# A change to a kernel

A Trainium2 kernel in Tile. Each change is traced through the code before it is run; then its result is given, and at the end why.

## The inputs

From the reference program:

~~~python
kernel_name = 'mk_seq_preln_d2_jaxref_r8_b5bab5'
~~~

The reference program's inputs, by name, type and shape:

~~~text
L0_attn_seq: float32 [2, 1024, 128]
L0_attn_ln_g: float32 [128]
L0_attn_ln_b: float32 [128]
L0_attn_in_proj_w: float32 [512, 128]
L0_attn_conv_w: float32 [256, 4]
L0_attn_conv_b: float32 [256]
L0_attn_x_proj_w: float32 [40, 256]
L0_attn_dt_proj_w: float32 [256, 8]
L0_attn_dt_proj_b: float32 [256]
L0_attn_A_log: float32 [256, 16]
L0_attn_D: float32 [256]
L0_attn_out_proj_w: float32 [128, 256]
L0_attn_res_scale: float32 []
L0_ffn_gate_W: float32 [128, 8]
L0_ffn_gate_b: float32 [8]
L0_ffn_W1: float32 [8, 128, 256]
L0_ffn_b1: float32 [8, 256]
L0_ffn_W2: float32 [8, 256, 128]
L0_ffn_b2: float32 [8, 128]
L0_ffn_ln_gamma: float32 [128]
L0_ffn_ln_beta: float32 [128]
L1_attn_Wq: float32 [6, 128, 128]
L1_attn_Wk: float32 [6, 128, 128]
L1_attn_bq: float32 [6, 128]
L1_attn_bk: float32 [6, 128]
L1_attn_ln1_w: float32 [6, 128]
L1_attn_ln1_b: float32 [6, 128]
L1_attn_ln2_w: float32 [6, 128]
L1_attn_ln2_b: float32 [6, 128]
L1_attn_ln3_w: float32 [6, 128]
L1_attn_ln3_b: float32 [6, 128]
L1_attn_W1: float32 [6, 512, 128]
L1_attn_b1: float32 [6, 512]
L1_attn_W2: float32 [6, 128, 512]
L1_attn_b2: float32 [6, 128]
L1_ffn_w_gate: float32 [352, 128]
L1_ffn_w_up: float32 [352, 128]
L1_ffn_w_down: float32 [128, 352]
~~~

## The kernel

This version passes the check below. Parts that the changes do not touch are left out, as marked.

~~~python
from contextlib import ExitStack
import concourse.bass as bass
import concourse.tile as tile
from concourse import mybir
from concourse.masks import make_identity
F32 = mybir.dt.float32
BF16 = mybir.dt.bfloat16
AF = mybir.ActivationFunctionType
ALU = mybir.AluOpType
AX = mybir.AxisListType
PSUM = bass.MemoryType.PSUM
P = 128
EPS = 1e-5
B, L, D = 2, 1024, 128
NT = B * L // P
TB = L // P
# ... lines 17 to 20 left out
NE, HE = 8, 256
NL, NH, DH, FF = 6, 16, 8, 512
DECAY = 16.0
FI = 352
BLK = 16
class Ctx:
    def __init__(self, tc, const):
        self.tc, self.nc = tc, tc.nc
        nc = self.nc
        self.ident = const.tile([P, P], F32, name="ident")
# ... lines 31 to 37 left out
def norm_stats(c, pool, src, n, who):
    nc = c.nc
    st = pool.tile([P, n, 6], F32, tag="ln_st", name=f"st_{who}")
    mv = pool.tile([P, n, 2], F32, tag="ln_mv", name=f"mv_{who}")
# ... lines 42 to 45 left out
    v = pool.tile([P, n], F32, tag="ln_v", name=f"v_{who}")
    nc.vector.tensor_scalar(v, mv[:, :, 1], EPS, None, ALU.add)
    y = pool.tile([P, n], F32, tag="ln_y", name=f"y_{who}")
    nc.scalar.activation(y, v, AF.Ln, bias=c.zero)
    nc.scalar.activation(y, y, AF.Exp, bias=c.zero, scale=-0.5)
# ... lines 51 to 54 left out
    r = pool.tile([P, n], F32, tag="ln_r", name=f"r_{who}")
    nc.vector.tensor_mul(r, y, w)
    return mv, r
def norm(c, pool, dst, src, n, who):
    mv, r = norm_stats(c, pool, src, n, who)
    for t in range(n):
        c.nc.vector.tensor_scalar(
            dst[:, t, :], src[:, t, :], mv[:, t, 0:1], r[:, t : t + 1], ALU.subtract, ALU.mult
        )
def norm_affine(c, pool, dst, src, n, gain, shift, who):
    mv, r = norm_stats(c, pool, src, n, who)
# ... lines 66 to 74 left out
def transposed(c, psum, dst, src, n, who):
    nc = c.nc
    for q in range(0, n, 4):
        m = min(4, n - q)
        ps = psum.tile([P, 512], F32, tag="ps", name=f"tp_{who}_{q}")
        for t in range(m):
            nc.tensor.transpose(ps[:, t * P : (t + 1) * P], src[:, q + t, :], c.ident)
        nc.scalar.copy(dst[:, q * P : (q + m) * P], ps[:, : m * P])
def mamba(c, x, w):
    nc, tc = c.nc, c.tc
    NCT = DI // P
    with ExitStack() as ctx:
        wp = ctx.enter_context(tc.tile_pool(name="a_w", bufs=1))
        small = ctx.enter_context(tc.tile_pool(name="a_small", bufs=2))
        big = ctx.enter_context(tc.tile_pool(name="a_big", bufs=1))
        loop = ctx.enter_context(tc.tile_pool(name="a_loop", bufs=2))
        psum = ctx.enter_context(tc.tile_pool(name="a_ps", bufs=2, space=PSUM))
# ... lines 92 to 119 left out
        ps = psum.tile([P, 512], F32, tag="ps", name="ps_xpw")
# ... lines 121 to 127 left out
        ps = psum.tile([P, 512], F32, tag="ps", name="ps_dtw")
# ... lines 129 to 136 left out
        nc.scalar.activation(na, alog, AF.Exp, bias=c.zero)
# ... lines 138 to 144 left out
        for b in range(B):
# ... lines 146 to 151 left out
            for q in range(0, TB, 4):
                ps = psum.tile([P, 512], F32, tag="ps", name=f"ps_xn_{b}_{q}")
                for t in range(4):
                    nc.tensor.transpose(ps[:, t * P : (t + 1) * P], xn[:, q + t, :], c.ident)
                nc.vector.tensor_scalar(
                    xnT[b][:, q * P : (q + 4) * P], ps, lng, lnb, ALU.mult, ALU.add
                )
        xc, zs = [], []
        for b in range(B):
            xp = big.tile([P, NCT, L + KC - 1], F32, tag="xp", name=f"xp_{b}")
            nc.gpsimd.memset(xp[:, :, : KC - 1], 0.0)
            z = big.tile([P, NCT, L], F32, tag="zs", bufs=2, name=f"zs_{b}")
            for k in range(2 * NCT):
                for h in range(L // 512):
                    ps = psum.tile([P, 512], F32, tag="ps", name=f"ps_in_{b}_{k}_{h}")
# ... lines 167 to 173 left out
                    if k < NCT:
                        nc.scalar.copy(
                            xp[:, k, KC - 1 + h * 512 : KC - 1 + (h + 1) * 512], ps
                        )
                    else:
                        nc.scalar.activation(
                            z[:, k - NCT, h * 512 : (h + 1) * 512], ps, AF.Silu, bias=c.zero
                        )
            zs.append(z)
            xs = big.tile([P, NCT, L], F32, tag="xc", bufs=2, name=f"xc_{b}")
            for k in range(NCT):
                a = loop.tile([P, L], F32, tag="yc", name=f"cv_{b}_{k}")
                nc.vector.tensor_scalar(
                    a, xp[:, k, 0:L], cw[:, k, 0:1], cb[:, k, :], ALU.mult, ALU.add
                )
                for j in range(1, KC):
                    nc.vector.scalar_tensor_tensor(
                        a, xp[:, k, j : j + L], cw[:, k, j : j + 1], a, ALU.mult, ALU.add
                    )
                nc.scalar.activation(xs[:, k, :], a, AF.Silu, bias=c.zero)
            xc.append(xs)
        c.exp_ln_tables()
        bc, dt, dtx, y = [], [], [], []
        for b in range(B):
            dtr = big.tile([DTR, L], F32, tag="dtr", name=f"dtr_{b}")
            bcs = big.tile([2 * NS, L], F32, tag="bc", bufs=2, name=f"bc_{b}")
            for h in range(L // 512):
                hs = slice(h * 512, (h + 1) * 512)
                for dst, lo, hi in ((dtr, 0, DTR), (bcs, DTR, nx)):
                    ps = psum.tile([P, 512], F32, tag="ps", name=f"ps_x_{b}_{h}_{lo}")
                    for k in range(NCT):
                        nc.tensor.matmul(
                            ps[: hi - lo, :],
                            xpT[:, k, lo:hi],
                            xc[b][:, k, hs],
# ... lines 209 to 211 left out
                    nc.scalar.copy(dst[:, hs], ps[: hi - lo, :])
            bc.append(bcs)
            d = big.tile([P, NCT, L], F32, tag="dt", bufs=2, name=f"dt_{b}")
            for k in range(NCT):
                for h in range(L // 512):
                    hs = slice(h * 512, (h + 1) * 512)
                    ps = psum.tile([P, 512], F32, tag="ps", name=f"ps_dt_{b}_{k}_{h}")
                    nc.tensor.matmul(
                        ps, dtwT[:, k * P : (k + 1) * P], dtr[:, hs], start=True, stop=True
                    )
                    u = loop.tile([P, 512], F32, tag="sp_u", name=f"u_{b}_{k}_{h}")
                    nc.scalar.activation(u, ps, AF.Abs, bias=dtb[:, k, :])
                    nc.scalar.activation(u, u, AF.Exp, bias=c.zero, scale=-1.0)
                    ww = loop.tile([P, 512], F32, tag="sp_w", name=f"w_{b}_{k}_{h}")
                    nc.vector.tensor_scalar(ww, u, 1.0, None, ALU.add)
                    lg = loop.tile([P, 512], F32, tag="sp_l", name=f"l_{b}_{k}_{h}")
                    nc.scalar.activation(lg, ww, AF.Ln, bias=c.zero)
                    nc.vector.scalar_tensor_tensor(
                        ww, ww, -1.0, u, ALU.add, ALU.subtract
                    )
                    nc.vector.tensor_sub(lg, lg, ww)
                    nc.vector.tensor_scalar(u, ps, dtb[:, k, :], 0.0, ALU.add, ALU.max)
                    nc.vector.tensor_add(d[:, k, hs], lg, u)
            dt.append(d)
            dx = big.tile([P, NCT, L], F32, tag="dtx", bufs=2, name=f"dtx_{b}")
            nc.gpsimd.tensor_mul(dx, d, xc[b])
            dtx.append(dx)
            for k in range(NCT):
                nc.vector.tensor_scalar(
                    xc[b][:, k, :], xc[b][:, k, :], dskip[:, k, :], None, ALU.mult
                )
            y.append(xc[b])
        for b in range(B):
            for j in range(NS):
                both = []
                for o in (j, NS + j):
                    ps = psbc.tile([P, L], F32, tag="bc", name=f"ps_bc_{b}_{o}")
                    for h in range(L // 512):
                        hs = slice(h * 512, (h + 1) * 512)
                        nc.tensor.matmul(
                            ps[:, hs], sel[:, o, :], bc[b][:, hs], start=True, stop=True
                        )
                    both.append(ps)
                for k in range(NCT):
                    da = loop.tile([P, L], F32, tag="da", name=f"da_{b}_{j}_{k}")
                    nc.scalar.activation(
                        da, dt[b][:, k, :], AF.Exp, bias=c.zero, scale=na[:, k, j : j + 1]
                    )
                    db = loop.tile([P, L], F32, tag="db", name=f"db_{b}_{j}_{k}")
                    nc.vector.tensor_mul(db, dtx[b][:, k, :], both[0])
                    hh = loop.tile([P, L], F32, tag="hh", name=f"hh_{b}_{j}_{k}")
                    nc.vector.tensor_tensor_scan(hh, da, db, 0.0, ALU.mult, ALU.add)
                    yc = loop.tile([P, L], F32, tag="yc", name=f"yc_{b}_{j}_{k}")
                    nc.vector.tensor_mul(yc, hh, both[1])
# ... lines 266 to 268 left out
            for q in range(0, TB, 4):
                ps = psum.tile([P, 512], F32, tag="ps", name=f"ps_o_{b}_{q}")
# ... lines 271 to 279 left out
                t0 = b * TB + q
                nc.vector.scalar_tensor_tensor(
# ... lines 282 to 285 left out
                    ALU.mult,
                    ALU.add,
                )
def load_moe(c, wp, w):
    nc = c.nc
    t = {}
    t["w1"] = wp.tile([P, NE, HE], F32, name="m_w1")
    nc.gpsimd.dma_start(t["w1"], w["W1"].rearrange("e d h -> d e h"))
    t["w2"] = wp.tile([P, NE, HE // P, D], F32, name="m_w2")
    nc.gpsimd.dma_start(t["w2"], w["W2"].rearrange("e (c p) d -> p e c d", p=P))
    return t
def moe(c, x, w, t):
    nc, tc = c.nc, c.tc
    NHC = HE // P
    with ExitStack() as ctx:
        wp = ctx.enter_context(tc.tile_pool(name="b_w", bufs=1))
        small = ctx.enter_context(tc.tile_pool(name="b_small", bufs=2))
        big = ctx.enter_context(tc.tile_pool(name="b_big", bufs=1))
        loop = ctx.enter_context(tc.tile_pool(name="b_loop", bufs=3))
        psum = ctx.enter_context(tc.tile_pool(name="b_ps", bufs=2, space=PSUM))
        psh = ctx.enter_context(tc.tile_pool(name="b_psh", bufs=2, space=PSUM))
        pso = ctx.enter_context(tc.tile_pool(name="b_pso", bufs=2, space=PSUM))
# ... lines 308 to 312 left out
        nc.sync.dma_start(b1n, w["b1"].rearrange("e (c p) -> (e c) p", p=P))
# ... lines 314 to 319 left out
        for i in range(NT):
            nc.sync.dma_start(b2d[i * NE : (i + 1) * NE, i, :], w["b2"])
        b1 = wp.tile([P, NE * NHC], F32, name="b1")
        ps = psum.tile([P, 512], F32, tag="ps", name="ps_b1")
        nc.tensor.transpose(ps[:, : NE * NHC], b1n, c.ident[: NE * NHC, : NE * NHC])
        nc.scalar.copy(b1, ps[:, : NE * NHC])
        first = wp.tile([P, NE, NE], F32, name="first")
        nc.gpsimd.memset(first, 1.0)
        nc.gpsimd.affine_select(
            out=first,
            in_=first,
# ... lines 331 to 337 left out
        for q in range(0, NT, 4):
            norm(c, small, u[:, q : q + 4, :], x[:, q : q + 4, :], 4, f"b0_{q}")
        uT = big.tile([P, NT * P], F32, name="uT")
        transposed(c, psum, uT, u, NT, "u")
        ps = psum.tile([P, 512], F32, tag="ps", name="ps_gate")
# ... lines 343 to 347 left out
        nc.vector.tensor_add(
            g,
            ps[:, : NT * NE].rearrange("p (t e) -> p t e", e=NE),
            gb.unsqueeze(1).to_broadcast([P, NT, NE]),
# ... lines 352 to 354 left out
        nc.vector.tensor_sub(g, g, gm.unsqueeze(2).to_broadcast([P, NT, NE]))
        nc.scalar.activation(g, g, AF.Exp, bias=c.zero)
        nc.vector.tensor_reduce(gm, g, AX.X, ALU.add)
        nc.vector.reciprocal(gm, gm)
        nc.vector.tensor_mul(g, g, gm.unsqueeze(2).to_broadcast([P, NT, NE]))
        shape = [P, NT, NE, NE]
        of_f = g.unsqueeze(2).to_broadcast(shape)
        of_e = g.unsqueeze(3).to_broadcast(shape)
        before = big.tile(shape, F32, name="before")
        nc.vector.tensor_tensor(before, of_f, of_e, ALU.is_equal)
        nc.vector.tensor_mul(
            before.rearrange("p t e f -> p t (e f)"),
            before.rearrange("p t e f -> p t (e f)"),
            first.rearrange("p e f -> p (e f)").unsqueeze(1).to_broadcast([P, NT, NE * NE]),
        )
        more = big.tile(shape, F32, name="more")
# ... lines 371 to 373 left out
        nc.vector.tensor_reduce(rank, before, AX.X, ALU.add)
        hot, val = [], []
        for i in range(2):
            o = big.tile([P, NT, NE], F32, name=f"hot_{i}")
            nc.vector.tensor_scalar(o, rank, float(i), None, ALU.is_equal)
# ... lines 379 to 381 left out
            nc.vector.tensor_reduce(v, hv, AX.X, ALU.add)
            hot.append(o)
            val.append(v)
        eo = [big.tile([P, NT, D], F32, name=f"eo_{i}") for i in range(2)]
        inT = [uT, big.tile([P, NT * P], F32, name="boostT")]
        for i in range(2):
            ps = psum.tile([P, 512], F32, tag="ps", name=f"ps_hot_{i}")
            nc.tensor.transpose(ps[:, :P], hot[i].rearrange("p t e -> p (t e)"), c.ident)
            hotT = loop.tile([P, P], F32, tag="hotT", name=f"hotT_{i}")
            nc.scalar.copy(hotT, ps[:, :P])
            for q in range(0, NT, 4):
                ps = psum.tile([P, 512], F32, tag="ps", name=f"ps_b2_{i}_{q}")
# ... lines 394 to 400 left out
                nc.scalar.copy(eo[i][:, q : q + 4, :].rearrange("p t d -> p (t d)"), ps)
            for q in range(0, NT, 4):
                if i == 1:
                    bo = loop.tile([P, 4, D], F32, tag="bo", name=f"bo_{q}")
                    nc.vector.scalar_tensor_tensor(
                        bo, eo[0][:, q : q + 4, :], 0.5, u[:, q : q + 4, :], ALU.mult, ALU.add
                    )
                    transposed(c, psum, inT[1][:, q * P : (q + 4) * P], bo, 4, f"bo_{q}")
                for e in range(NE):
                    hT = loop.tile([P, NHC, 512], F32, tag="hT", name=f"hT_{i}_{q}_{e}")
                    ph = psh.tile([P, NHC, 512], F32, tag="ph", name=f"ph_{i}_{q}_{e}")
                    for k in range(NHC):
                        nc.tensor.matmul(
                            ph[:, k, :],
                            t["w1"][:, e, k * P : (k + 1) * P],
                            inT[i][:, q * P : (q + 4) * P],
                            start=True,
                            stop=True,
                        )
                        nc.scalar.activation(
                            hT[:, k, :],
                            ph[:, k, :],
                            AF.Relu,
                            bias=b1[:, e * NHC + k : e * NHC + k + 1],
                        )
                    po = pso.tile([P, 4, D], F32, tag="po", name=f"po_{i}_{q}_{e}")
                    for m in range(4):
                        for k in range(NHC):
                            nc.tensor.matmul(
                                po[:, m, :],
                                hT[:, k, m * P : (m + 1) * P],
                                t["w2"][:, e, k, :],
                                start=k == 0,
                                stop=k == NHC - 1,
                            )
                    for m in range(4):
                        nc.vector.scalar_tensor_tensor(
                            eo[i][:, q + m, :],
                            po[:, m, :],
                            hot[i][:, q + m, e : e + 1],
                            eo[i][:, q + m, :],
                            ALU.mult,
                            ALU.add,
                        )
        for q in range(0, NT, 4):
            for m in range(q, q + 4):
                for i in range(2):
                    nc.vector.scalar_tensor_tensor(
                        u[:, m, :], eo[i][:, m, :], val[i][:, m : m + 1], u[:, m, :],
                        ALU.mult, ALU.add,
                    )
            o = loop.tile([P, 4, D], F32, tag="bo", name=f"fo_{q}")
            norm_affine(c, small, o, u[:, q : q + 4, :], 4, gam, bet, f"b1_{q}")
            nc.gpsimd.tensor_add(x[:, q : q + 4, :], o, x[:, q : q + 4, :])
def load_encoder(c, wp, w):
    nc = c.nc
    t = {}
    for k, n in (("b1", NL * FF // P), ("bq", NL), ("bk", NL)):
        t[k] = wp.tile([n, P], F32, name=f"e_{k}n")
# ... lines 460 to 472 stand in the diff
        nc, tc = self.nc, self.tc
        pool = lambda name, bufs, **kw: ctx.enter_context(tc.tile_pool(name=name, bufs=bufs, **kw))
        self.wp = pool("c_w", 1)
        self.wl = pool("c_wl", 2)
        self.small = pool("c_small", 3)
        self.act = pool("c_act", 2)
        self.parts = pool("c_parts", 1)
        self.ep = pool("c_e", 13)
        self.kp = pool("c_k", 5)
        self.qp = pool("c_q", 2)
        self.loop = pool("c_loop", 2)
        self.dram = pool("c_dram", 2, space=bass.MemoryType.DRAM)
        self.pss = pool("c_pss", 3, space=PSUM)
        self.psa = pool("c_psa", 1, space=PSUM)
        self.scale = float(DH) ** -0.5
        wp = self.wp
        nrel = 2 * L - P
        self.rel = wp.tile([P, nrel], F32, name="rel")
        nc.gpsimd.iota(
            self.rel,
            pattern=[[-1, nrel]],
            base=L - P,
            channel_multiplier=1,
            allow_small_or_imprecise_dtypes=True,
# ... lines 497 to 523 stand in the diff
        raw["w1"] = wl.tile([P, FF // P, D], F32, tag="e_W1", bufs=1, name=f"e_W1_{l}")
# ... lines 525 to 634 stand in the diff
        qk = self.qk[b]
        n = len(qk["qt"])
        q = self.qp.tile([self.ROWS, NH, 2 * P], BF16, tag="q", name=f"q_{qk['who']}_{n}")
        for r in range(9):
# ... lines 639 to 645 stand in the diff
    def load_keys(self, b):
# ... lines 647 to 725 stand in the diff
        m, hh = divmod(s, NH)
        qk = a["qk"]
        if hh == 0:
            for k in ("nm", "z"):
                a[k, m] = self.small.tile([P, NH], F32, tag=k, name=f"{k}_{a['who']}_{m}")
            if m % 2 == 0 and m + 2 < TB:
                self.load_queries(a["b"])
        if m == 0 and hh % self.GH == 0 and hh // self.GH + 2 < NH // self.GH:
            self.load_keys(a["b"])
        sc = self.psum(f"sc_{a['who']}_{s}")
        q = qk["qt"][m // 2][:, hh, (m % 2) * P : (m % 2 + 1) * P]
        for i in range(L // 512):
            ss = slice(i * 512, (i + 1) * 512)
            nc.tensor.matmul(
                sc[:, ss], q, qk["kt"][hh // self.GH][:, hh % self.GH, ss], start=True, stop=True
            )
        nc.vector.tensor_reduce(a["nm", m][:, hh : hh + 1], sc, AX.X, ALU.max, negate=True)
        a["sc", s] = sc
    def exponentials(self, a, s):
        m, hh = divmod(s, NH)
        e = self.ep.tile([P, L], F32, tag="e", name=f"e_{a['who']}_{s}")
        self.nc.scalar.activation(
            e,
            a.pop(("sc", s)),
            AF.Exp,
            bias=a["nm", m][:, hh : hh + 1],
# ... lines 752 to 775 stand in the diff
            a["acc", m] = [
                self.psa.tile([P, 4, P], F32, tag=f"acc{k}", name=f"acc_{a['who']}_{m}_{k}")
                for k in range(2)
            ]
        half, two = divmod(i, 2)
        for j in (2 * two, 2 * two + 1):
            e = a["e", s + j]
            if half:
                del a["e", s + j]
# ... lines 785 to 791 stand in the diff
                    start=hh + j == 0 and n == 0,
# ... lines 793 to 877 stand in the diff
def encoder(c, x, w, t):
    with ExitStack() as ctx:
        e = Encoder(c, ctx, x, w, t)
        with c.tc.manual_schedule(
            engines={
                mybir.EngineType.PE,
                mybir.EngineType.DVE,
                mybir.EngineType.Activation,
                mybir.EngineType.Pool,
            }
        ):
            e.run()
def fp4(c, pool, dst, src, n, who):
    nc = c.nc
    rows = src.shape[0]
    cols = n * BLK
    blocks = "p (n k) -> p n k"
    am = pool.tile([P, n], F32, tag=f"q_am{n}", name=f"am_{who}")[:rows]
    nc.vector.tensor_reduce(
        am, src.rearrange(blocks, k=BLK), AX.X, ALU.max, apply_absolute_value=True
    )
    sc = pool.tile([P, n], F32, tag=f"q_sc{n}", name=f"sc_{who}")[:rows]
    nc.vector.tensor_scalar(sc, am, 1.0 / 6.0, 1e-12, ALU.mult, ALU.max)
    nc.vector.reciprocal(am, sc)
    sg = pool.tile([P, cols], F32, tag=f"q_sg{n}", name=f"sg_{who}")[:rows]
    nc.scalar.activation(sg, src, AF.Sign, bias=c.zero[:rows])
    a = pool.tile([P, cols], F32, tag=f"q_a{n}", name=f"a_{who}")[:rows]
    nc.scalar.activation(a, src, AF.Abs, bias=c.zero[:rows])
    nc.gpsimd.tensor_mul(
        a.rearrange(blocks, k=BLK),
        a.rearrange(blocks, k=BLK),
        am.unsqueeze(2).to_broadcast([rows, n, BLK]),
    )
    q = pool.tile([P, cols], F32, tag=f"q_q{n}", name=f"q_{who}")[:rows]
    nc.vector.tensor_scalar(q, a, 5.0, 2.0, ALU.is_gt, ALU.mult)
    for mid in (3.5, 2.5):
        nc.vector.scalar_tensor_tensor(q, a, mid, q, ALU.is_gt, ALU.add)
    nc.vector.tensor_scalar(q, q, 2.0, None, ALU.mult)
    for mid in (1.75, 1.25, 0.75, 0.25):
        nc.vector.scalar_tensor_tensor(q, a, mid, q, ALU.is_gt, ALU.add)
    nc.vector.scalar_tensor_tensor(q, q, 0.5, sg, ALU.mult, ALU.mult)
    nc.gpsimd.tensor_mul(
        dst.rearrange(blocks, k=BLK),
        q.rearrange(blocks, k=BLK),
        sc.unsqueeze(2).to_broadcast([rows, n, BLK]),
# ... lines 923 to 933 left out
def fp4_ffn(c, x, out, t):
    nc, tc = c.nc, c.tc
    chunks = [(0, P), (P, P), (2 * P, FI - 2 * P)]
    with ExitStack() as ctx:
        wp = ctx.enter_context(tc.tile_pool(name="d_w", bufs=1))
        small = ctx.enter_context(tc.tile_pool(name="d_small", bufs=3))
        loop = ctx.enter_context(tc.tile_pool(name="d_loop", bufs=3))
        psum = ctx.enter_context(tc.tile_pool(name="d_ps", bufs=3, space=PSUM))
        psg = ctx.enter_context(tc.tile_pool(name="d_psg", bufs=2, space=PSUM))
        wT = {}
        for k in ("w_gate", "w_up"):
            wT[k] = wp.tile([P, FI], F32, name=f"f_{k}T")
            ps = psum.tile([P, 512], F32, tag="ps", name=f"ps_{k}")
            for i, (at, m) in enumerate(chunks):
                wq = loop.tile([P, D], F32, tag="wq", name=f"wq_{k}_{i}")
                fp4(c, small, wq[:m], t[k][:m, i, :], D // BLK, f"{k}_{i}")
                nc.tensor.transpose(ps[:, at : at + m], wq[:m], c.ident[:m, :m])
            nc.scalar.copy(wT[k], ps[:, :FI])
        wd = wp.tile([P, FI], F32, name="f_wd")
        fp4(c, small, wd, t["w_down"], FI // BLK, "w_down")
        wdT = wp.tile([P, 3, D], F32, name="f_wdT")
        ps = psum.tile([P, 512], F32, tag="ps", name="ps_wd")
        for i, (at, m) in enumerate(chunks):
            nc.tensor.transpose(ps[:m, i * D : (i + 1) * D], wd[:, at : at + m], c.ident)
            nc.scalar.copy(wdT[:m, i, :], ps[:m, i * D : (i + 1) * D])
        uqT = wp.tile([P, NT * P], F32, name="f_uqT")
        for q in range(0, NT, 4):
            u = loop.tile([P, 4, D], F32, tag="u", name=f"u_{q}")
            norm(c, small, u, x[:, q : q + 4, :], 4, f"d0_{q}")
            uq = loop.tile([P, 4, D], F32, tag="uq", name=f"uq_{q}")
            fp4(
                c,
                small,
# ... lines 967 to 971 left out
            transposed(c, psum, uqT[:, q * P : (q + 4) * P], uq, 4, f"uq_{q}")
        for m in range(NT):
# ... lines 974 to 978 left out
            hg = loop.tile([P, FI], F32, tag="hg", name=f"hg_{m}")
            nc.scalar.activation(hg, pg[:, :FI], AF.Silu, bias=c.zero)
            nc.vector.tensor_mul(hg, hg, pu[:, :FI])
            hq = loop.tile([P, FI], F32, tag="hq", name=f"hq_{m}")
            fp4(c, small, hq, hg, FI // BLK, f"h_{m}")
            ps = psum.tile([P, 512], F32, tag="ps", name=f"ps_hq_{m}")
            for i, (at, k) in enumerate(chunks):
                nc.tensor.transpose(ps[:k, i * P : (i + 1) * P], hq[:, at : at + k], c.ident)
            hqT = loop.tile([P, 3, P], F32, tag="hqT", name=f"hqT_{m}")
            nc.scalar.copy(hqT[:, 0:2, :].rearrange("p c t -> p (c t)"), ps[:, : 2 * P])
            k = chunks[2][1]
            nc.scalar.copy(hqT[:k, 2, :], ps[:k, 2 * P : 3 * P])
            po = psum.tile([P, 512], F32, tag="ps", name=f"po_{m}")
            for i, (at, k) in enumerate(chunks):
                nc.tensor.matmul(po[:, :D], hqT[:k, i, :], wdT[:k, i, :], start=i == 0, stop=i == 2)
            o = loop.tile([P, D], F32, tag="o", name=f"o_{m}")
            nc.vector.tensor_add(o, po[:, :D], x[:, m, :])
            nc.sync.dma_start(out[m * P : (m + 1) * P, :], o)
def part(w, prefix):
    return {k[len(prefix) :]: v for k, v in w.items() if k.startswith(prefix)}
def program(tc, w, out):
    with ExitStack() as ctx:
        const = ctx.enter_context(tc.tile_pool(name="const", bufs=1))
        xs = ctx.enter_context(tc.tile_pool(name="x", bufs=1))
# ... lines 1003 to 1008 left out
        with tc.tile_pool(name="w_moe", bufs=1) as wp:
            tm = load_moe(c, wp, part(w, "L0_ffn_"))
            mamba(c, x, part(w, "L0_attn_"))
            moe(c, x, part(w, "L0_ffn_"), tm)
        with tc.tile_pool(name="w_enc", bufs=1) as wp:
            te = load_encoder(c, wp, part(w, "L1_attn_"))
            encoder(c, x, part(w, "L1_attn_"), te)
        with tc.tile_pool(name="w_fp4", bufs=1) as wp:
            tf = load_fp4(c, wp, part(w, "L1_ffn_"))
# ... lines 1018 to 1028 left out
def kernel(**inputs):
    import numpy as np
    import concourse.bacc as bacc
    from concourse.bass_utils import run_bass_kernel_spmd
    nc = bacc.Bacc("TRN2", target_bir_lowering=False, num_devices=1)
    arrays, w = {}, {}
    for name in _INS:
        a = np.ascontiguousarray(inputs[name])
        arrays[f"in_{name}"] = a
        w[name] = nc.dram_tensor(
            f"in_{name}", a.shape, mybir.dt.from_np(a.dtype), kind="ExternalInput"
        ).ap()
    out = nc.dram_tensor("out", (B, L, D), F32, kind="ExternalOutput").ap()
# ... lines 1042 to 1045 left out
~~~

## The check

Each version is built for the chip and then run in the instruction-level simulator with its race detector on. The run must end, and the outputs must be finite and agree with the reference within bounds. A version can fail by a data race, a semaphore race, a deadlock, NaN or inf, wrong values, a read of memory that it has not written, or a refusal by the build. The simulator fills memory that was never written with NaN and refuses most reads of bytes that still belong to an earlier tile. Tile gives a tile its slot at its first write; tiles of one tag take their slots in the order in which the code first writes them, while other ready work may be reordered; a deadlock over slots is found when the kernel is built. The race detector takes semaphore waits and drains, with what follows from them, as order. Queue order serves between TensorE's matmuls and transposes, except in the row-tile case below; on another engine it does not order a compute instruction's write after an earlier compute instruction's read, whatever the distance. It also counts as data races, when nothing orders them, two engines on one PSUM bank and 32-partition quadrant, reads included; two matmuls from different row tiles of one tiling mode into one bank and quadrant; and two Pool instructions in which different Q7 cores both read or both write the same 16 partitions, the cores being counted from each operand's start partition. A wait on an engine's compute instruction covers its earlier compute instructions. Most reads of SBUF or PSUM bytes last written under another tensor's name are refused, padding included.

## Change 1, to the kernel above

~~~diff
--- before.py
+++ after.py
@@ -460,13 +460,15 @@
         nc.gpsimd.dma_start(t[k], w[k].rearrange("l (c p) -> (l c) p", p=P))
     return t
 LNS = ("ln1_w", "ln1_b", "ln2_w", "ln2_b", "ln3_w", "ln3_b", "b2")
+HOLD, WAIT = "hold", "wait"
 class Encoder:
     NPART = 3
-    LAG = 10
-    PIECES = 72
     ROWS = 9 * DH
     GH = 4
     GT = 4
+    LAG = 10
+    TH = TB // 2
+    HL = L // 2
     def __init__(self, c, ctx, x, w, t):
         self.c, self.nc, self.tc = c, c.nc, c.tc
         self.x, self.w, self.t = x, w, t
@@ -497,27 +499,30 @@
         )
         nc.scalar.activation(self.rel, self.rel, AF.Abs, bias=c.zero)
         nc.scalar.activation(self.rel, self.rel, AF.Exp, bias=c.zero, scale=-1.0 / DECAY)
-        nc.vector.tensor_scalar(self.rel, self.rel, float(NH), None, ALU.mult)
         self.cols = {}
         for k in ("b1", "bq", "bk"):
             n = t[k].shape[0]
+            src = t[k]
+            if k != "b1":
+                src = wp.tile([n, DH, NH], F32, name=f"e_{k}o")
+                nc.gpsimd.tensor_copy(src, t[k].rearrange("l (h d) -> l d h", d=DH))
+                src = src.rearrange("l d h -> l (d h)")
             ps = self.psum(f"ps_e_{k}")
-            nc.tensor.transpose(ps[:, :n], t[k], c.ident[:n, :n])
+            nc.tensor.transpose(ps[:, :n], src, c.ident[:n, :n])
             self.cols[k] = wp.tile([P, n], F32, name=f"e_{k}")
             nc.scalar.mul(self.cols[k], ps[:, :n], self.scale if k == "bq" else 1.0)
         self.eps = wp.tile([P, 1], F32, name="eps")
         nc.gpsimd.memset(self.eps, EPS)
         self.weights = {}
         self.h = [None] * B
+        self.hn = [None] * B
         self.r = [None] * B
         self.qk = [None] * B
     def psum(self, name):
         return self.pss.tile([P, L], F32, tag="sc", name=name)
     def layer(self, l):
-        if l in self.weights:
-            return self.weights[l]
         nc, w, wl = self.nc, self.w, self.wl
-        raw = {}
+        raw, t = {}, {}
         raw["wqk"] = wl.tile([P, 2, D], F32, tag="e_Wqk", bufs=1, name=f"e_Wqk_{l}")
         for i, k in enumerate(("Wq", "Wk")):
             nc.sync.dma_start(raw["wqk"][:, i, :], w[k][l])
@@ -525,110 +530,132 @@
         nc.sync.dma_start(raw["w1"], w["W1"][l].rearrange("(c p) i -> p c i", p=P))
         raw["w2"] = wl.tile([P, FF // P, P], F32, tag="e_W2", bufs=1, name=f"e_W2_{l}")
         nc.sync.dma_start(raw["w2"], w["W2"][l].rearrange("o (c p) -> o c p", p=P))
-        t = {}
         for k in LNS:
             t[k] = wl.tile([P, D], F32, tag=f"e_{k}", name=f"e_{k}_{l}")
             nc.sync.dma_start(t[k], w[k][l].partition_broadcast(P))
+        for _ in range(8):
+            yield WAIT
         for k, r in raw.items():
             n = r.shape[1]
             t[k] = wl.tile([P, n * P], F32, tag=f"{k}T", name=f"{k}T_{l}")
             ps = self.psum(f"ps_{k}_{l}")
             for i in range(n):
                 nc.tensor.transpose(ps[:, i * P : (i + 1) * P], r[:, i, :], self.c.ident)
-            nc.scalar.copy(t[k], ps[:, : n * P])
+            yield HOLD
+            if k == "wqk":
+                nc.scalar.copy(
+                    t[k].rearrange("p (i d h) -> p i h d", i=n, d=DH),
+                    ps[:, : n * P].rearrange("p (i h d) -> p i h d", i=n, d=DH),
+                )
+            else:
+                nc.scalar.copy(t[k], ps[:, : n * P])
+            yield
         self.weights[l] = t
-        return t
     def hidden(self, b, who):
         h = self.act.tile([P, TB, D + 1], F32, tag=f"x{b}", name=f"h_{who}")
         self.nc.gpsimd.memset(h[:, :, D : D + 1], 1.0)
         return h
     def transposed(self, src, who):
+        n = src.shape[1]
         ps = self.psum(f"tp_{who}")
-        for t in range(TB):
-            self.nc.tensor.transpose(ps[:, t * P : (t + 1) * P], src[:, t, :D], self.c.ident)
-        dst = self.act.tile([P, L], F32, tag="hT", bufs=1, name=f"hT_{who}")
-        self.nc.scalar.copy(dst, ps)
+        for t in range(n):
+            self.nc.tensor.transpose(ps[:, t * P : (t + 1) * P], src[:, t, :], self.c.ident)
+        yield HOLD
+        dst = self.act.tile([P, n * P], F32, tag="hT", name=f"hT_{who}")
+        self.nc.scalar.copy(dst, ps[:, : n * P])
+        yield
         return dst
     def norm(self, dst, src, who, gain=None, shift=None):
         nc, small, c = self.nc, self.small, self.c
-        n = TB
+        n = src.shape[1]
         st = small.tile([P, n, 6], F32, tag="ln_st", name=f"st_{who}")
         mv = small.tile([P, n, 2], F32, tag="ln_mv", name=f"mv_{who}")
-        for q in range(0, n, 4):
-            for t in range(q, q + 4):
-                nc.vector.bn_stats(st[:, t, :], src[:, t, :D])
+        for q in range(0, n, 2):
+            for t in range(q, q + 2):
+                nc.vector.bn_stats(st[:, t, :], src[:, t, :])
             yield
         for t in range(n):
             nc.vector.bn_aggr(mv[:, t, :], st[:, t, :])
         yield
-        yield
+        yield WAIT
+        var = mv[:, :, 1]
         y = small.tile([P, n], F32, tag="ln_y", name=f"y_{who}")
-        nc.scalar.activation(y, mv[:, :, 1], AF.Ln, bias=self.eps)
+        nc.scalar.activation(y, var, AF.Ln, bias=self.eps)
         nc.scalar.activation(y, y, AF.Exp, bias=c.zero, scale=-0.5)
         yield
+        yield WAIT
+        r = small.tile([P, n], F32, tag="ln_r", name=f"r_{who}")
+        nc.gpsimd.tensor_mul(r, y, y)
+        v = small.tile([P, n], F32, tag="ln_v", name=f"v_{who}")
+        nc.gpsimd.tensor_scalar(v, var, 1.0, EPS, ALU.mult, ALU.add)
+        nc.gpsimd.tensor_mul(r, r, v)
+        nc.gpsimd.tensor_scalar(r, r, -0.5, 1.5, ALU.mult, ALU.add)
+        nc.gpsimd.tensor_mul(r, r, y)
+        nc.gpsimd.tensor_mul(v, mv[:, :, 0], r)
+        nc.gpsimd.tensor_scalar(v, v, -1.0, 0.0, ALU.mult, ALU.add)
         yield
-        r = small.tile([P, n], F32, tag="ln_r", name=f"r_{who}")
-        nc.vector.scalar_tensor_tensor(r, y, -0.5, y, ALU.mult, ALU.mult)
-        yield
-        nc.vector.scalar_tensor_tensor(r, mv[:, :, 1], EPS, r, ALU.add, ALU.mult)
-        yield
-        nc.vector.scalar_tensor_tensor(r, r, 1.5, y, ALU.add, ALU.mult)
-        shape = [P, n, D]
-        nc.vector.tensor_sub(
-            dst[:, :, :D], src[:, :, :D], mv[:, :, 0:1].to_broadcast(shape)
-        )
-        yield
-        nc.vector.tensor_mul(dst[:, :, :D], dst[:, :, :D], r.unsqueeze(2).to_broadcast(shape))
-        yield
+        yield WAIT
+        for q in range(0, n, 2):
+            for t in range(q, q + 2):
+                nc.scalar.activation(
+                    dst[:, t, :],
+                    src[:, t, :],
+                    AF.Identity,
+                    bias=v[:, t : t + 1],
+                    scale=r[:, t : t + 1],
+                )
+            yield
         if gain is not None:
-            nc.gpsimd.tensor_mul(
-                dst[:, :, :D], dst[:, :, :D], gain.unsqueeze(1).to_broadcast(shape)
-            )
+            shape = [P, n, D]
+            nc.gpsimd.tensor_mul(dst, dst, gain.unsqueeze(1).to_broadcast(shape))
             yield
-            nc.gpsimd.tensor_add(
-                dst[:, :, :D], dst[:, :, :D], shift.unsqueeze(1).to_broadcast(shape)
-            )
+            nc.gpsimd.tensor_add(dst, dst, shift.unsqueeze(1).to_broadcast(shape))
             yield
-            yield
-    def project(self, l, b):
+            yield WAIT
+            yield WAIT
+    def project(self, l, b, half):
         nc = self.nc
-        who = f"{l}_{b}"
-        tl = self.layer(l)
-        yield
-        hT = self.transposed(self.h[b], f"h_{who}")
-        yield
-        yield
-        dr = []
+        who = f"{l}_{b}_{half}"
+        while l not in self.weights:
+            yield WAIT
+        tl = self.weights[l]
+        th, at = self.TH, half * self.HL
+        if half == 0:
+            dr = [
+                self.dram.tile([self.NPART, P, L], BF16, tag=f"d_{k}", name=f"d_{k}_{l}_{b}")
+                for k in ("bq", "bk")
+            ]
+            self.qk[b] = {"who": f"{l}_{b}", "q": dr[0], "k": dr[1], "kt": [], "qt": []}
+        qk = self.qk[b]
+        hT = yield from self.transposed(self.hn[b][:, th * half : th * half + th, :D], f"h_{who}")
         for i, k in enumerate(("bq", "bk")):
             ps = self.psum(f"ps_{k}_{who}")
-            for s in range(L // 512):
-                ss = slice(s * 512, (s + 1) * 512)
-                nc.tensor.matmul(
-                    ps[:, ss], tl["wqk"][:, i * P : (i + 1) * P], hT[:, ss], start=True, stop=True
-                )
-                yield
-            o = self.parts.tile([P, L], F32, tag="qk", name=f"{k}_{who}")
+            nc.tensor.matmul(
+                ps[:, : self.HL], tl["wqk"][:, i * P : (i + 1) * P], hT, start=True, stop=True
+            )
+            yield HOLD
+            o = self.parts.tile([P, self.HL], F32, tag="qk", bufs=2, name=f"{k}_{who}")
             nc.scalar.activation(
                 o,
-                ps,
+                ps[:, : self.HL],
                 AF.Identity,
                 bias=self.cols[k][:, l : l + 1],
                 scale=self.scale if i == 0 else 1.0,
             )
             yield
-            d = self.dram.tile([self.NPART, P, L], BF16, tag=f"d_{k}", name=f"d_{k}_{who}")
+            d = (qk["q"], qk["k"])[i]
             for j in range(self.NPART):
-                part = self.parts.tile([P, L], BF16, tag=f"part{j}", name=f"part_{k}_{who}_{j}")
+                part = self.parts.tile(
+                    [P, self.HL], BF16, tag=f"part{j}", name=f"part_{k}_{who}_{j}"
+                )
                 nc.gpsimd.tensor_copy(part, o)
                 if j < self.NPART - 1:
                     nc.gpsimd.tensor_sub(o, o, part)
-                nc.sync.dma_start(d[j], part)
+                nc.sync.dma_start(d[j, :, at : at + self.HL], part)
                 yield
-                yield
-            dr.append(d)
-        self.qk[b] = {"who": who, "q": dr[0], "k": dr[1], "kt": [], "qt": []}
-        self.load_queries(b)
-        for g in range(2):
+        if half == 1:
+            self.load_queries(b)
+            self.load_keys(b)
             self.load_keys(b)
         yield
     def load_queries(self, b):
@@ -639,7 +666,7 @@
             self.nc.sync.dma_start(
                 q[r * DH : (r + 1) * DH],
                 qk["q"][r // 3, :, n * 2 * P : (n + 1) * 2 * P].rearrange(
-                    "(h d) t -> d h t", d=DH
+                    "(d h) t -> d h t", d=DH
                 ),
             )
         qk["qt"].append(q)
@@ -647,79 +674,68 @@
         qk = self.qk[b]
         g = len(qk["kt"])
         k = self.kp.tile([self.ROWS, self.GH, L], BF16, tag="k", name=f"k_{qk['who']}_{g}")
-        n = self.GH * DH
-        for r in range(9):
+        n = 3 * DH
+        src = qk["k"].rearrange("j (d h) t -> (j d) h t", d=DH)
+        for r in range(3):
             self.nc.sync.dma_start(
-                k[r * DH : (r + 1) * DH],
-                qk["k"][r % 3, g * n : (g + 1) * n, :].rearrange("(h d) t -> d h t", d=DH),
+                k[r * n : (r + 1) * n], src[:, g * self.GH : (g + 1) * self.GH, :]
             )
         qk["kt"].append(k)
-    def between(self, l, b):
+    def between(self, l, b, half):
         nc, act = self.nc, self.act
         NF = FF // P
-        who = f"{l}_{b}"
-        tl = self.layer(l)
-        r = self.r[b]
+        who = f"{l}_{b}_{half}"
+        tl = self.weights[l]
+        th, hl = self.TH, self.HL
+        hs = slice(half * th, half * th + th)
+        r = self.r[b][:, hs, :]
         yield from self.norm(r, r, f"c1_{who}", tl["ln1_w"], tl["ln1_b"])
         yield from self.norm(r, r, f"c2_{who}", tl["ln2_w"], tl["ln2_b"])
-        h2T = self.transposed(r, f"h2_{who}")
-        yield
-        h2b = act.tile([P, TB, D], F32, tag="h2b", bufs=1, name=f"h2b_{who}")
-        nc.gpsimd.tensor_add(h2b, r, tl["b2"].unsqueeze(1).to_broadcast([P, TB, D]))
-        yield
-        for q in range(0, TB, 4):
-            ff = act.tile([P, NF, 4 * P], F32, tag="ff", bufs=1, name=f"ff_{who}_{q}")
-            for k in range(0, NF, 2):
-                ps = self.psum(f"ps_f1_{who}_{q}_{k}").rearrange("p (k t) -> p k t", k=2)
-                for i in range(2):
-                    nc.tensor.matmul(
-                        ps[:, i, :],
-                        tl["w1"][:, (k + i) * P : (k + i + 1) * P],
-                        h2T[:, q * P : (q + 4) * P],
-                        start=True,
-                        stop=True,
-                    )
-                    if i == 0:
-                        yield
-                yield
-                for i in range(2):
-                    nc.scalar.activation(
-                        ff[:, k + i, :],
-                        ps[:, i, :],
-                        AF.Relu,
-                        bias=self.cols["b1"][:, l * NF + k + i : l * NF + k + i + 1],
-                    )
-                    yield
-            ps = self.psum(f"ps_f2_{who}_{q}")
-            for m in range(4):
-                for k in range(NF):
-                    nc.tensor.matmul(
-                        ps[:, m * P : (m + 1) * P],
-                        ff[:, k, m * P : (m + 1) * P],
-                        tl["w2"][:, k * P : (k + 1) * P],
-                        start=k == 0,
-                        stop=k == NF - 1,
-                    )
-                yield
-            nc.vector.tensor_add(
-                r[:, q : q + 4, :].rearrange("p t d -> p (t d)"),
-                ps[:, : 4 * P],
-                h2b[:, q : q + 4, :].rearrange("p t d -> p (t d)"),
+        h2T = yield from self.transposed(r, f"h2_{who}")
+        h2b = act.tile([P, th, D], F32, tag="h2b", bufs=1, name=f"h2b_{who}")
+        nc.gpsimd.tensor_add(h2b, r, tl["b2"].unsqueeze(1).to_broadcast([P, th, D]))
+        ff = act.tile([P, NF, hl], F32, tag="ff", bufs=1, name=f"ff_{who}")
+        for k in range(NF):
+            ps = self.psum(f"ps_f1_{who}_{k}")
+            nc.tensor.matmul(
+                ps[:, :hl], tl["w1"][:, k * P : (k + 1) * P], h2T, start=True, stop=True
+            )
+            yield HOLD
+            nc.scalar.activation(
+                ff[:, k, :],
+                ps[:, :hl],
+                AF.Relu,
+                bias=self.cols["b1"][:, l * NF + k : l * NF + k + 1],
             )
             yield
-        hn = self.hidden(b, who)
+        for m in range(th):
+            ps = self.psum(f"ps_f2_{who}_{m}")
+            for k in range(NF):
+                nc.tensor.matmul(
+                    ps[:, :P],
+                    ff[:, k, m * P : (m + 1) * P],
+                    tl["w2"][:, k * P : (k + 1) * P],
+                    start=k == 0,
+                    stop=k == NF - 1,
+                )
+            yield HOLD
+            nc.vector.tensor_add(r[:, m, :], ps[:, :P], h2b[:, m, :])
+            yield
+        if half == 0:
+            self.hn[b] = self.hidden(b, f"{l}_{b}")
+        hn = self.hn[b][:, hs, :D]
         yield from self.norm(hn, r, f"c3_{who}", tl["ln3_w"], tl["ln3_b"])
-        self.h[b] = hn
         if l + 1 < NL:
-            yield from self.project(l + 1, b)
+            yield from self.project(l + 1, b, half)
         else:
-            bs = slice(b * TB, (b + 1) * TB)
-            nc.gpsimd.tensor_add(self.x[:, bs, :], hn[:, :, :D], self.x[:, bs, :])
+            at = b * TB + half * th
+            nc.gpsimd.tensor_add(self.x[:, at : at + th, :], hn, self.x[:, at : at + th, :])
     def begin(self, i):
         l, b = divmod(i, B)
         who = f"{l}_{b}"
         r = self.act.tile([P, TB, D], F32, tag="r", name=f"r_{who}")
         self.r[b] = r
+        self.h[b] = self.hn[b]
         return {"l": l, "b": b, "who": who, "h": self.h[b], "r": r, "qk": self.qk[b]}
     def scores(self, a, s):
         nc = self.nc
@@ -752,24 +768,14 @@
             accum_out=a["z", m][:, hh : hh + 1],
         )
         a["e", s] = e
-    def inverted(self, a, s):
-        m, hh = divmod(s, NH)
-        rz = self.small.tile([P, self.GT], F32, tag="rz", bufs=4, name=f"rz_{a['who']}_{s}")
-        self.nc.vector.reciprocal(rz, a["z", m][:, hh : hh + self.GT])
-        a["rz", s] = rz
     def scaled(self, a, s):
         nc = self.nc
         m, hh = divmod(s, NH)
-        rz = a.pop(("rz", s))
+        rz = self.small.tile([P, self.GT], F32, tag="rz", bufs=4, name=f"rz_{a['who']}_{s}")
+        nc.vector.reciprocal(rz, a["z", m][:, hh : hh + self.GT])
         for i in range(self.GT):
             e = a["e", s + i]
-            if hh + i == NH - 1:
-                at = L - P - m * P
-                nc.vector.scalar_tensor_tensor(
-                    e, e, rz[:, i : i + 1], self.rel[:, at : at + L], ALU.mult, ALU.add
-                )
-            else:
-                nc.gpsimd.tensor_scalar(e, e, rz[:, i : i + 1], 1.0, ALU.mult, ALU.mult)
+            nc.gpsimd.tensor_scalar(e, e, rz[:, i : i + 1], 1.0, ALU.mult, ALU.mult)
     def added(self, a, s, i):
         m, hh = divmod(s, NH)
         if hh == 0 and i == 0:
@@ -785,7 +791,7 @@
             for n in range(4):
                 at = (4 * half + n) * P
                 self.nc.tensor.matmul(
-                    a["acc", m][half][:, n, :],
+                    a["acc", m][half][:, 3 - n, :],
                     e[:, at : at + P],
                     self.c.ident,
                     is_transpose=True,
@@ -793,85 +799,125 @@
                     stop=hh + j == NH - 1,
                     skip_group_check=True,
                 )
+    def shifted(self, a, m, half):
+        t = self.loop.tile([P, self.HL], F32, tag="mean", name=f"mean_{a['who']}_{m}_{half}")
+        at = L - P - (4 * half + 3 - m) * P
+        self.nc.vector.scalar_tensor_tensor(
+            t,
+            a["acc", m][half].rearrange("p n q -> p (n q)"),
+            1.0 / NH,
+            self.rel[:, at : at + self.HL],
+            ALU.mult,
+            ALU.add,
+        )
+        a["mean", m, half] = t
     def second(self, a, m, half):
-        if half == 0:
-            a["prT", m] = self.loop.tile([P, TB, P], F32, tag="prT", name=f"prT_{a['who']}_{m}")
+        t = self.loop.tile([P, 4, P], F32, tag="prT", bufs=4, name=f"prT_{a['who']}_{m}_{half}")
         self.nc.scalar.activation(
-            a["prT", m][:, 4 * half : 4 * half + 4, :],
-            a["acc", m][half],
+            t.rearrange("p n q -> p (n q)"),
+            a.pop(("mean", m, half)),
             AF.Exp,
             bias=self.c.zero,
-            scale=1.0 / NH,
-        )
+        )
+        a["prT", m, half] = t
     def mixed(self, a, m):
-        nc = self.nc
-        prT = a.pop(("prT", m))
+        prT = [a.pop(("prT", m, half)) for half in range(2)]
         sa = self.psum(f"sa_{a['who']}_{m}")
         for n in range(TB):
-            nc.tensor.matmul(
-                sa[:, : D + 1], prT[:, n, :], a["h"][:, n, :], start=n == 0, stop=n == TB - 1
-            )
-        yield
+            self.nc.tensor.matmul(
+                sa[:, : D + 1],
+                prT[n // 4][:, 3 - n % 4, :],
+                a["h"][:, n, :],
+                start=n == 0,
+                stop=n == TB - 1,
+            )
+        a["sa", m] = sa
+    def residual(self, a, m):
+        nc = self.nc
+        sa = a.pop(("sa", m))
         rz2 = self.small.tile([P, 1], F32, tag="rz2", name=f"rz2_{a['who']}_{m}")
         nc.vector.reciprocal(rz2, sa[:, D : D + 1])
-        yield
         nc.vector.scalar_tensor_tensor(
             a["r"][:, m, :], sa[:, :D], rz2, a["h"][:, m, :D], ALU.mult, ALU.add
         )
-        yield
     def run(self):
+        th = self.TH
+        drain(self.layer(0))
         for b in range(B):
-            hb = self.hidden(b, f"in_{b}")
-            drain(self.norm(hb, self.x[:, b * TB : (b + 1) * TB, :], f"c0_{b}"))
-            self.h[b] = hb
-        drain(self.project(0, 0))
-        between = self.project(0, 1)
+            self.hn[b] = self.hidden(b, f"in_{b}")
+            for half in range(2):
+                hs = slice(half * th, half * th + th)
+                src = self.x[:, b * TB : (b + 1) * TB, :][:, hs, :]
+                drain(self.norm(self.hn[b][:, hs, :D], src, f"c0_{b}_{half}"))
+        for half in range(2):
+            drain(self.project(0, 0, half))
         steps = TB * NH
         n = NL * B * steps
         lag, gt = self.LAG, self.GT
         atts = {}
+        work = []
+        def add(b, pieces):
+            work.append([b, pieces, None])
+        def advance(i):
+            if i >= len(work):
+                return False
+            try:
+                work[i][2] = next(work[i][1])
+                return work[i][2] is not WAIT
+            except StopIteration:
+                del work[i]
+                return False
+        def release():
+            for i in range(len(work)):
+                if work[i][2] is HOLD:
+                    advance(i)
+                    return
         def of(s):
             return atts[s // steps], s % steps
-        mixed, done = iter(()), 0
+        for half in range(2):
+            add(1, self.project(0, 1, half))
         for s in range(n + lag + gt + 6):
+            release()
+            t = s - lag - gt - 4
+            if t >= 0 and t % NH == NH - gt:
+                a, ts = of(t)
+                m = ts // NH
+                self.residual(a, m)
+                if m % th == th - 1:
+                    add(a["b"], self.between(a["l"], a["b"], m // th))
             if s < n:
                 if s % steps == 0:
-                    if s:
-                        drain(between)
-                    atts[s // steps] = self.begin(s // steps)
+                    i = s // steps
+                    while any(b == i % B for b, _, _ in work):
+                        advance(0)
+                    atts[i] = self.begin(i)
+                    if i % B == B - 1 and i // B + 1 < NL:
+                        work.insert(0, [None, self.layer(i // B + 1), None])
                 self.scores(*of(s))
             if s % gt == 1 and gt < s <= n + 1:
-                self.inverted(*of(s - gt - 1))
-            if s % gt == 2 and gt < s <= n + 2:
-                self.scaled(*of(s - gt - 2))
+                self.scaled(*of(s - gt - 1))
             t, i = divmod(s - lag, gt)
             t *= gt
+            last = 0 <= t < n and t % NH == NH - gt and i % 2
             if 0 <= t < n:
                 self.added(*of(t), i)
-                if t % NH == NH - gt and i % 2:
+                if last:
                     a, ts = of(t)
-                    self.second(a, ts // NH, i // 2)
+                    self.shifted(a, ts // NH, i // 2)
             if s < n:
                 self.exponentials(*of(s))
-            next(mixed, None)
-            t = s - lag - gt - 1
-            if t % NH == NH - gt and t >= 0:
+            if last:
+                self.second(a, ts // NH, i // 2)
+            t = s - lag - gt - 3
+            if t >= 0 and t % NH == NH - gt:
                 a, ts = of(t)
-                mixed = self.mixed(a, ts // NH)
-                next(mixed)
-            t -= 3
-            if t % steps == steps - gt and t >= 0:
-                a, _ = of(t)
-                drain(between)
-                between, done = self.between(a["l"], a["b"]), 0
-                started = s
-            elif s > lag + gt + 6:
-                first = started if s > steps + lag + gt else lag + gt + 6
-                room = steps - lag - gt - NH
-                while done * room < (s - first) * self.PIECES:
-                    next(between, None)
-                    done += 1
-        drain(between)
+                self.mixed(a, ts // NH)
+            else:
+                first = 1 if s % 4 == 3 and len(work) > 1 else 0
+                if not advance(first):
+                    advance(1 - first)
+        while work:
+            advance(0)
 def drain(pieces):
     for _ in pieces:
         pass
~~~

### Trace

1. Hunks in order.
- Constants: HOLD/WAIT, LAG 10 kept, TH=4, HL=512; PIECES goes.
- Init: `rel` loses its NH factor; bq and bk are permuted to d-major; `hn` is added.
- `layer` becomes a generator; wqk columns are permuted.
- `transposed`/`norm` work on 4 tiles; tags hT (2 bufs), ln_v; normalisation moves to Pool and ACT.
- `project` and `between` work by halves; tags qk, part, h2b, ff shrink; the DRAM tiles d_bq, d_bk get half writes.
- `load_queries`/`load_keys`: new row order.
- `scaled` is Pool only; `added` writes slot 3-n; `shifted` (tag mean), `second` (prT, 4 bufs), `mixed` and `residual` are split.
- `run`: work list with `release` and `advance`.

2. Head order. The wqk copy writes column d*16+h from PSUM column h*8+d. The bias is copied by `"l (h d) -> l d h"` into a `[n, DH, NH]` tile and flattened as `(d h)`, so its row is also d*16+h. `load_queries` splits `(d h)`. In `load_keys`, j has stride 131072 and d has 16*1024=16384; 8*16384=131072, so `(j d)` merges. Row r*24+j*8+d equals the old (3r+j)*8+d, with part j=r%3. The query side keeps `r // 3`. The products match.

3. Are the distances right after transposition? `rel` is L-P+p-col before abs. In `shifted`, column = at+(3-n)*128+q with at = 896-(4*half+3-m)*128. The value is p+(4*half+n)*128-m*128-q, which is key minus query, and abs makes the sign harmless. Extremes: half 1, m=0 gives at=0; half 0, m=7 gives at=1408, ending at 1920=nrel. Scale: formerly (sum+16*rel)/16, now sum/16+rel. `mixed` reads `prT[n // 4][:, 3 - n % 4, :]`, the slot that was written. Closed.

4. Accumulator bits. `start=hh + j == 0 and n == 0` now lands on slot 3. The Trainium skill's PSUM page says the first matmul clears bits over the whole bank, so slots 2, 1, 0 overwrite next and then accumulate. `acc` is one bank per half. `shifted` for half 0 comes at i=1, and the next m writes that bank three steps later, after it in code. `shifted` has one PSUM input, legal on VectorE.

5. Norm. Pool computes r=y*y, v=var+EPS, r=r*v, r=1.5-0.5r, r=r*y, then v=-mean*r; ACT applies r*x+v. This is the Newton step as before. The rewrite of v after its read follows a chain through r (each op reads what the last wrote), so the waits order it. All Pool operands are SBUF and start at partition 0. Every tile is written before it is read; the ones column of `hn` comes from `hidden`'s memset, in half 0.

6. PSUM slots: `sc` has 3 bufs of two banks, plus two acc banks, 8 in all. In step s `release` closes the held tile, `scores` opens one and `exponentials` closes it, then `advance` opens at most one, since a HOLD returns True. On steps s%16==13 `mixed` opens `sa` instead, and `residual` closes it at s+1. At most two are open. Closed.

7. `e` slots: group t is scaled at t+5, transposed at t+10..t+13. e_t is last read at t+12 and e_(t+13) is written at t+13; 13 slots suffice. prT: half 1 is written at t+13, mixed at t+17, and the next half 0 comes at t+27.

8. Can two `between` generators meet in `h2b` or `ff` (bufs=1)? A generator takes 28 advances in two norms, 2 in the transpose, 8+8 in the FFN, 14 in the third norm and about 13 in `project`: 73, of which 12 are releases, so about 61 main steps. Half 0 is added at relative step 78 (t=60), half 1 at 142. At 127 half 0 is in its third norm. `layer(1)` is inserted at 0 at s=128; its 8 WAITs pass the turn to half 0, which then WAITs for the weights until about 141. Half 1 starts at 142 with a quarter of the turns plus WAITs. Half 0 ends near 153, when half 1 has only a few advances and needs about 30 to reach `h2b`. Later overlaps are roughly 10 to 20 steps and again fall on norm three or `project` of the older one. hT, open at most once per generator, has 2 bufs. Closed on these counts.

9. Can `begin` spin? `while any(b == i % B ...)` advances only item 0. For (l,1), older b=1 items stand ahead of the b=0 items. For (l+1,0), the layer stands at 0 ahead of `between(l,0,1)`. So a project waiting on weights is never ahead of the layer while being drained. `project(0,1,0)` sets `self.qk[1]` at s=0; half 1 starts at s=3 at the earliest.

10. `self.qk[b]` is replaced in half 0's project, while `load_queries(a["b"])` uses it. The last such load is at m=4, relative step 64; `between` is not even added before 78. Scores use `a["qk"]`. The d tiles of (l,b) are thus read fully in code before (l+1,b) writes its own.

11. Slots of q (2) and k (5). `project(0,1,1)` ends near s=22, while q0 and q1 of (0,0) are open and four key groups are held. The new q waits for q0, free after step 31; then q2 waits for q1, free after step 63, and is needed at 64. The second new key waits for group 0, free after step 115. Does that block the q2 load behind it on the DMA queue? SP is not in `manual_schedule(engines=...)`, and other ready work may be reordered, so q2 need not follow the key. The former pacing also loaded these keys early: about 20 pieces at 72 per 98 steps, near s=47, with the q3 load after it. The risk remains but no cycle is shown. In steady state the project ends near relative step 88: q waits until 96, the second key until 115, and no needed DMA falls between.

12. Weights: `layer(l+1)` reuses slots of l-1; `between(l-1,1,1)` was drained before the insertion at (l,1). `hn` reuses the slot of two layers back, whose readers all precede. Last step: residual for t=n-4 is at s=n+14, inside the range of n+20; the rest is drained.

13. Space per partition: +4096 mean, +1024 permuted biases, small ln_v; -2048 h2b, -3072 parts (qk and prT equal), and smaller ln_st. The net is about zero or lower.

14. Forecast: index algebra, scales, initialisation and slot lifetimes all close. The riskiest new access is the early q and k load from `project(0,1,1)`; it closes on q1 being released by the scores of step 63, before q2 is needed at 64, and on SP being outside the manual order. If it failed, the build would find a slot deadlock. A pass is the likelier result.

Verdict before the run: it passes the check (chance of passing: 77 in 100).

### Result

The version passed the check. It also gave the right result on a Trainium2 chip.

## Why change 1 passed

A near version deadlocked:

~~~text
DeadlockException: Deadlock detected!
Tile e_ln1_w_2_8349 (needed by I-8350, InstDMACopy from kernel.py::534) is waiting for a slot of tag 'e_ln1_w' of pool 'c_wl' (bufs=2); all of that tag's slots are held by e_ln1_w_0_3144, e_ln1_w_1_3601.
Tile e_ln1_b_2_8351 (needed by I-8352, InstDMACopy from kernel.py::534) is waiting for a slot of tag 'e_ln1_b' of pool 'c_wl' (bufs=2); all of that tag's slots are held by e_ln1_b_0_3146, e_ln1_b_1_3603.
Tile e_ln2_w_2_8353 (needed by I-8354, InstDMACopy from kernel.py::534) is waiting for a slot of tag 'e_ln2_w' of pool 'c_wl' (bufs=2); all of that tag's slots are held by e_ln2_w_0_3148, e_ln2_w_1_3605.
[cut]
~~~

From that version to this one (the hunks that bear on the fault; 13 others are left out):

~~~diff
--- before.py
+++ after.py
@@ -611,8 +612,11 @@
             nc.gpsimd.tensor_add(dst, dst, shift.unsqueeze(1).to_broadcast(shape))
             yield
-            yield
+            yield WAIT
+            yield WAIT
     def project(self, l, b, half):
         nc = self.nc
         who = f"{l}_{b}_{half}"
+        while l not in self.weights:
+            yield WAIT
         tl = self.weights[l]
         th, at = self.TH, half * self.HL
@@ -873,14 +885,13 @@
                 self.residual(a, m)
                 if m % th == th - 1:
-                    work.append(self.between(a["l"], a["b"], m // th))
+                    add(a["b"], self.between(a["l"], a["b"], m // th))
             if s < n:
                 if s % steps == 0:
                     i = s // steps
-                    if i:
-                        while len(work) > (1 if i > 1 else 0):
-                            advance(0)
+                    while any(b == i % B for b, _, _ in work):
+                        advance(0)
                     atts[i] = self.begin(i)
-                    if i % B == 0 and i // B + 1 < NL:
-                        work.append(self.layer(i // B + 1))
+                    if i % B == B - 1 and i // B + 1 < NL:
+                        work.insert(0, [None, self.layer(i // B + 1), None])
                 self.scores(*of(s))
             if s % gt == 1 and gt < s <= n + 1:
~~~

The easiest break was the reuse of the two weight slots. `layer(l+1)` takes the slots of layer l-1 (`e_ln1_w` and the others, bufs=2), so under the manual engine order it is safe when every reader of layer l-1 precedes it in code.

`between(l-1,1,1)` is the last reader, and it is only added 14 steps into attention (l,0). This version runs `while any(b == i % B for b, _, _ in work)` at the start of (l,1), which drains that generator. Only then, under `i % B == B - 1`, does it insert the layer at place 0. Projects that come early are held by `while l not in self.weights: yield WAIT`.

The near version appended the layer at `i % B == 0`. At s=256 that is `layer(2)`, while `between(0,1,1)`, which reads weights 0, is added later (at s=270 if the near version has this version's offsets, which its printed hunks do not show). The message shows this: `e_ln1_w_2_8349` waits, and the slots are held by `e_ln1_w_0_3144` and `e_ln1_w_1_3601`.

The part of the message printed here does not name what closes the cycle. Likely it is layer 2's ACT copies into slots such as those of `w1T`, held in the manual order ahead of the ACT work of `between(0,1,1)`.

The rule comes from the code's order, the slot rules and the message.

The trace in hindsight. Step 12 decided it: "`between(l-1,1,1)` was drained before the insertion at (l,1)" is the line the near version broke.

The recounts hold: 73 yields with 12 releases, additions at 78 and 142, `rel` ending at 1920, `e` reuse at t+13, and +4096+1024-2048-3072 = 0 bytes before the smaller tiles. Step 1 has two slips that do not touch the verdict. `ff` does not shrink: it was `[P, NF, 4 * P]` and is `[P, NF, hl]` with hl=512, the same size. `scaled` is not Pool only: its `nc.vector.reciprocal` runs on VectorE, and only the scaling of `e` is all on Pool.

Step 14 ranked the early q and k load as riskiest, whereas the near run failed on weight slots. Step 11 rested partly on a guess about SP outside the manual order. The pass settles that doubt for this build, and step 8's estimated overlaps in `h2b` and `ff`.

To carry over. When a weight load is moved among interleaved generators under a manual engine order, find the last generator that reads the slot's old tile. Check that it is drained before the load's first write is emitted, including generators not yet added to the work list.
